# A change to a kernel

A Trainium2 kernel in Tile for eight cores. Each change is traced through the code before it is run; then its result is given, and at the end why.

## The inputs

From the reference program:

~~~python
kernel_name = 'mk_hybrid_d1_jaxref_r8_39ab5f'
~~~

The reference program's inputs, by name, type and shape, before any split over the cores:

~~~text
L0_attn_a_content: bfloat16 [4, 1024, 128]
L0_attn_a_Wq: bfloat16 [128, 128]
L0_attn_a_Wk: bfloat16 [128, 128]
L0_attn_a_Wv: bfloat16 [128, 128]
L0_attn_b_w_qkv: bfloat16 [384, 128]
L0_attn_b_w_out: bfloat16 [128, 128]
L0_attn_b_b_out: bfloat16 [128]
L0_ffn_router_w: bfloat16 [128, 8]
L0_ffn_expert_bias: bfloat16 [8]
L0_ffn_w1: bfloat16 [8, 128, 128]
L0_ffn_w2: bfloat16 [8, 128, 128]
L0_ffn_w3: bfloat16 [8, 128, 128]
L0_ffn_sw1: bfloat16 [128, 128]
L0_ffn_sw2: bfloat16 [128, 128]
L0_ffn_sw3: bfloat16 [128, 128]
~~~

## The kernel

This version passes the check below.

~~~python
import numpy as np
import concourse.bass as bass
import concourse.tile as tile
from concourse import mybir
F32 = mybir.dt.float32
BF16 = mybir.dt.bfloat16
I32 = mybir.dt.int32
U32 = mybir.dt.uint32
ALU = mybir.AluOpType
AF = mybir.ActivationFunctionType
AX = mybir.AxisListType
P = 128
H = 16
HD = 8
NE = 8
EPS = 1e-5
SCALE = HD ** -0.5
GROUPS = [list(range(8))]
def input_shard_spec():
    return {}
def _rope_table():
    inv = (1.0 / 10000.0 ** (np.arange(0, HD, 2, dtype=np.float32) / np.float32(HD))).astype(np.float32)
    t = np.arange(1024, dtype=np.float32)
    fr = t[:, None] * inv[None, :]
    c = np.cos(fr).T.astype(np.float32)
    s = np.sin(fr).T.astype(np.float32)
    cc = np.tile(np.concatenate([c, c], axis=0), (H, 1))
    ss = np.tile(np.concatenate([s, s], axis=0), (H, 1))
    return np.ascontiguousarray(np.stack([cc, ss], axis=1).reshape(P, 2, 2, 512).astype(np.float32))
def _size(shape):
    n = 1
    for d in shape[1:]:
        n *= d
    return n
class Ref:
    def __init__(self, tile, chain=(), shape=None):
        self.tile, self.chain, self.shape = tile, chain, shape
    def __getitem__(self, key):
        keys = key if isinstance(key, tuple) else (key,)
        shape = None
        if self.shape is not None:
            shape = []
            for d, k in zip(self.shape, keys + (slice(None),) * (len(self.shape) - len(keys))):
                if isinstance(k, slice):
                    shape.append(len(range(*k.indices(d))))
                elif not isinstance(k, int):
                    shape.append(1)
        return Ref(self.tile, self.chain + (("__getitem__", (key,), {}),), shape)
    def _then(self, name, shape, *a, **k):
        return Ref(self.tile, self.chain + ((name, a, k),), shape)
    def rearrange(self, *a, **k):
        return self._then("rearrange", None, *a, **k)
    def bitcast(self, *a):
        return self._then("bitcast", self.shape, *a)
    def broadcast_to(self, shape):
        return self._then("broadcast_to", list(shape), shape)
    def get(self):
        r = self.tile.real()
        for name, a, k in self.chain:
            r = getattr(r, name)(*a, **k)
        return r
class Lazy:
    def __init__(self, name, make, shape, dtype, slots=None, avail=0.0):
        self.name = name
        self.make, self.shape, self.dtype, self.slots, self.avail = make, list(shape), dtype, slots, avail
        self.obj, self.writers, self.readers, self.left, self.held = None, [], [], 0, False
    def real(self):
        if self.obj is None:
            self.obj = self.make()
        return self.obj
    def __getitem__(self, key):
        return Ref(self, (), self.shape)[key]
class Op:
    __slots__ = ("eng", "emit", "tiles", "cost", "prio", "deps", "end", "avail", "lag", "idx", "waits", "users", "what")
class Recorder:
    CROSS, SAME = 0.19, {"pe": 0.0, "act": 0.05, "dve": 0.13, "pool": 0.1, "sp": 0.1}
    def __init__(self):
        self.ops = []
        self.level = 1
        self.hold = 0.0
    def rec(self, eng, emit, reads, writes, cost, level=None, avail=0.0, lag=0.0):
        op = Op()
        op.what = " ".join(t.name for t in writes) + " <- " + " ".join(t.name for t in reads)
        op.eng, op.emit, op.cost, op.lag, op.idx = eng, emit, cost, lag, len(self.ops)
        op.prio = (self.level if level is None else level, op.idx)
        op.tiles = {id(t): t for t in (*reads, *writes)}.values()
        op.avail = max([avail, self.hold] + [t.avail for t in op.tiles])
        op.end, op.users = None, []
        deps = {}
        for t in reads:
            for w in t.writers:
                deps[w.idx] = w
        for t in writes:
            for o in t.readers:
                deps[o.idx] = o
            for w in t.writers:
                if w.eng != eng:
                    deps[w.idx] = w
        for t in op.tiles:
            t.left += 1
        for t in reads:
            t.readers.append(op)
        for t in writes:
            t.writers.append(op)
        deps.pop(op.idx, None)
        op.deps = list(deps.values())
        op.waits = len(op.deps)
        for d in op.deps:
            d.users.append(op)
        self.ops.append(op)
        return op
    def order(self):
        free = {e: 0.0 for e in self.SAME}
        cand = {e: [] for e in self.SAME}
        slots = {}
        for op in self.ops:
            if not op.waits:
                cand[op.eng].append(op)
            for t in op.tiles:
                if t.slots:
                    slots.setdefault(t.slots[0], [0.0] * t.slots[1])
        done = []
        def earliest(op):
            s = max(free[op.eng], op.avail)
            for d in op.deps:
                s = max(s, d.end + d.lag + (self.SAME[op.eng] if d.eng == op.eng else self.CROSS))
            need = {}
            for t in op.tiles:
                if t.slots and not t.held:
                    need[t.slots[0]] = need.get(t.slots[0], 0) + 1
            for tag, n in need.items():
                if len(slots[tag]) < n:
                    return None
                s = max(s, sorted(slots[tag])[n - 1])
            return s
        while len(done) < len(self.ops):
            best = None
            for e, ops in cand.items():
                starts = [(s, op) for op in ops for s in (earliest(op),) if s is not None]
                if not starts:
                    continue
                m = max(free[e], min(s for s, _ in starts)) + 0.02
                s, op = min(((s, op) for s, op in starts if s <= m), key=lambda x: x[1].prio)
                if best is None or s < best[0]:
                    best = (s, op)
            assert best is not None, "no instruction can go on"
            s, op = best
            cand[op.eng].remove(op)
            op.end = s + op.cost
            free[op.eng] = op.end
            for t in op.tiles:
                if t.slots and not t.held:
                    slots[t.slots[0]].remove(min(slots[t.slots[0]]))
                    t.held = True
                t.left -= 1
                if t.slots and not t.left:
                    slots[t.slots[0]].append(max(o.end for o in (*t.readers, *t.writers)) + self.CROSS)
            for u in op.users:
                u.waits -= 1
                if not u.waits:
                    cand[u.eng].append(u)
            done.append(op)
        self.length = max(o.end for o in done)
        return done
class Engine:
    def __init__(self, rec, name, real, cost):
        self.rec, self.name, self.real, self.cost = rec, name, real, cost
    def __getattr__(self, method):
        def call(level=None, sz=None, cost=None, also=(), **kw):
            writes = [v.tile for k, v in kw.items() if k in ("out", "accum_out") and isinstance(v, Ref)]
            reads = [v.tile for k, v in kw.items() if k not in ("out", "accum_out") and isinstance(v, Ref)]
            if cost is None:
                cost = self.cost(method, kw, sz)
            fn = getattr(self.real, method)
            def emit():
                fn(**{k: v.get() if isinstance(v, Ref) else v for k, v in kw.items()})
            return self.rec.rec(self.name, emit, [*reads, *also], writes, cost, level)
        return call
def _out_size(kw, sz):
    return sz if sz is not None else _size(kw["out"].shape)
def _pe_cost(method, kw, sz):
    ref = kw.get("rhs", kw.get("in_"))
    four = 4 if ref.tile.dtype == F32 else 1
    return 0.02 + four * 0.52e-3 * (sz or _out_size(kw, None))
def _act_cost(method, kw, sz):
    return 0.055 + 0.833e-3 * _out_size(kw, sz) + (0.1 if "accum_out" in kw else 0)
def _dve_cost(method, kw, sz):
    n = P if method == "bn_stats" else _out_size(kw, sz)
    if method == "tensor_reduce":
        n = sz or n
    ptr = any(isinstance(kw.get(k), Ref) for k in ("scalar1", "scalar"))
    fast = method == "tensor_tensor" and n >= 1024 and kw["out"].tile.dtype == BF16 and kw.get("op") == ALU.mult and sz is None
    return 0.07 + n * (0.53e-3 if fast else 1.05e-3) + (0.06 if ptr else 0)
def _pool_cost(method, kw, sz):
    return 0.15 + (1.0e-3 if method in ("affine_select", "memset") else 2.1e-3) * _out_size(kw, sz)
LIMIT = 64.0
def kernel(tc, ins, outs):
    nc = tc.nc
    out = outs[0]
    x_in = ins["L0_attn_a_content"].rearrange("b (h n) d -> b h n d", h=2)
    rtab = nc.inline_tensor(_rope_table())
    htab = nc.inline_tensor(np.repeat((np.arange(8) % 2).astype(np.float32), P).reshape(8, P, 1))
    pid = nc.sync.partition_id()
    batch, half = pid // 2, pid % 2
    vpid = nc.vector.partition_id()
    rec = Recorder()
    pe = Engine(rec, "pe", nc.tensor, _pe_cost)
    act = Engine(rec, "act", nc.scalar, _act_cost)
    vec = Engine(rec, "dve", nc.vector, _dve_cost)
    pool = Engine(rec, "pool", nc.gpsimd, _pool_cost)
    from contextlib import ExitStack
    with tc.sbuf_pool(name="cp", bufs=1) as cp, ExitStack() as st:
        def open_pools(st, s):
            return (st.enter_context(tc.sbuf_pool(name="wk" + s, bufs=3)), st.enter_context(tc.psum_pool(name="psS" + s, bufs=2)),
                    st.enter_context(tc.psum_pool(name="psY" + s, bufs=1)), st.enter_context(tc.psum_pool(name="psH" + s, bufs=3)))
        pools = list(open_pools(st, ""))
        def keep(name, shape, dt, avail=0.0):
            return Lazy(name, lambda: cp.tile(shape, dt, name=name), shape, dt, None, avail)
        def work(name, shape, dt, tag=None, bufs=3):
            tag = tag or name
            return Lazy(name, lambda: pools[0].tile(shape, dt, name=name, tag=tag, bufs=bufs), shape, dt, ("wk" + tag, bufs))
        def hps(shape, dt=F32):
            return Lazy("hps", lambda: pools[3].tile(shape, dt, name="hps", tag="hps"), shape, dt, ("hps", 3))
        def loaded(name, shape, dt, avail):
            t = keep(name, shape, dt, avail)
            return t, t.real()
        xn = []
        wa, wa_ = loaded("wa", [P, 3, P], BF16, 2.6)
        for j, n in ((1, "Wk"), (0, "Wq"), (2, "Wv")):
            nc.scalar.dma_start(out=wa_[:, j, :], in_=ins["L0_attn_a_" + n][:, :])
        for i, (hf, b) in enumerate(((half, 0), (half, 2), (1 - half, 0), (1 - half, 2))):
            t, t_ = loaded(f"xn{i}", [P, 2, P], BF16, 3.5 + 0.35 * i)
            nc.sync.dma_start(out=t_[:], in_=x_in[bass.ds(batch, 1), bass.ds(hf, 1), b * P:(b + 2) * P, :].rearrange("o q (b p) d -> p (o q b) d", p=P))
            xn.append(t)
        flag, flag_ = loaded("flag", [P, 1], F32, 5.5)
        nc.sync.dma_start(out=flag_[:], in_=htab[bass.ds(pid, 1), :, :].rearrange("o p f -> (o p) f"))
        wq_raw, wq_raw_ = loaded("wq_raw", [P, 4, P], BF16, 7.0)
        nc.sync.dma_start(out=wq_raw_[:, 0:3, :], in_=ins["L0_attn_b_w_qkv"].rearrange("(b e) d -> e b d", e=P))
        nc.sync.dma_start(out=wq_raw_[:, 3, :], in_=ins["L0_attn_b_w_out"][:, :])
        rw, rw_ = loaded("rw", [P, NE], BF16, 8.0)
        nc.sync.dma_start(out=rw_[:], in_=ins["L0_ffn_router_w"][:, :])
        ebias, ebias_ = loaded("ebias", [P, NE], F32, 16.0)
        bout, bout_ = loaded("bout", [P, P], F32, 16.0)
        w1, w1_ = loaded("w1", [P, 9, P], BF16, 14.0)
        w3, w3_ = loaded("w3", [P, 9, P], BF16, 14.0)
        w2, w2_ = loaded("w2", [P, 9, P], BF16, 14.0)
        for t_, r, sh in ((w1_, "L0_ffn_w1", "L0_ffn_sw1"), (w3_, "L0_ffn_w3", "L0_ffn_sw3"), (w2_, "L0_ffn_w2", "L0_ffn_sw2")):
            nc.sync.dma_start(out=t_[:, 8, :], in_=ins[sh][:, :])
            nc.sync.dma_start(out=t_[:, 0:8, :], in_=ins[r].rearrange("e d h -> d e h"))
        rope, rope_ = loaded("rope", [P, 2, 2, 512], F32, 18.0)
        nc.sync.dma_start(out=rope_[:, :, 0, :], in_=rtab[:, :, bass.ds(half, 1), :].rearrange("p a o t -> p a (o t)"))
        nc.sync.dma_start(out=rope_[:, :, 1, :], in_=rtab[:, :, bass.ds(1 - half, 1), :].rearrange("p a o t -> p a (o t)"))
        ones = keep("ones", [P, P], BF16)
        ident = keep("ident", [P, P], BF16)
        identf = keep("identf", [P, P], F32)
        hmask = [keep(f"hmask{i}", [P, 4, P], BF16) for i in range(4)]
        iota_e = keep("iota_e", [P, NE], F32)
        hone = keep("hone", [P, H, 1], BF16)
        rwf = keep("rwf", [P, NE], F32)
        rec.level = 0
        rec.rec("pool", lambda: nc.gpsimd.memset(ones.real()[:], 1.0), [], [ones], 0.3)
        pool.affine_select(out=ident[:], in_=ones[:], pattern=[[-1, P]], compare_op=ALU.is_equal, fill=0.0, base=0, channel_multiplier=1)
        pool.affine_select(out=hone[:], in_=ones[:, 0:H].rearrange("p (h o) -> p h o", o=1), pattern=[[-HD, H], [0, 1]], compare_op=ALU.is_ge, fill=0.0, base=0, channel_multiplier=1)
        for i in range(4):
            pool.affine_select(out=hmask[i][:], in_=hone[:, 4 * i:4 * i + 4, :].broadcast_to([P, 4, P]), pattern=[[HD, 4], [0, P]], compare_op=ALU.is_ge,
                               fill=0.0, base=HD - 1 + 4 * HD * i, channel_multiplier=-1)
        blk, blk2 = keep("blk", [P, P], BF16), keep("blk2", [P, P], BF16)
        def new_v(name, n):
            v = keep(name, [P, n, H, HD + 1], BF16)
            rec.rec("pool", lambda: nc.gpsimd.memset(v.real()[:, :, :, HD:HD + 1], 1.0), [], [v], 0.25)
            return v
        va = [new_v(f"va{c}", 2) for c in range(4)]
        rec.rec("pool", lambda: nc.gpsimd.iota(iota_e.real()[:], pattern=[[1, NE]], base=0, channel_multiplier=0, allow_small_or_imprecise_dtypes=True), [], [iota_e], 0.2)
        pool.tensor_copy(out=identf[:], in_=ident[:])
        pool.tensor_copy(out=rwf[:], in_=rw[:])
        rec.rec("pool", lambda: nc.gpsimd.dma_start(out=ebias_[:], in_=ins["L0_ffn_expert_bias"].rearrange("(o e) -> o e", o=1).broadcast_to([P, NE])), [], [], 0.8)
        rec.rec("pool", lambda: nc.gpsimd.dma_start(out=bout_[:], in_=ins["L0_attn_b_b_out"].rearrange("(o e) -> o e", o=1).broadcast_to([P, P])), [], [], 0.8)
        pool.tensor_scalar(out=w2[:], in0=w2[:], scalar1=0.5, scalar2=None, op0=ALU.mult)
        rec.level = 8
        pool.affine_select(out=blk[:].rearrange("p (h d) -> p h d", d=HD), in_=ones[:].rearrange("p (h d) -> p h d", d=HD), pattern=[[-HD, H], [0, HD]], compare_op=ALU.is_ge, fill=0.0, base=0, channel_multiplier=1, sz=P)
        pool.affine_select(out=blk2[:].rearrange("p (h d) -> p h d", d=HD), in_=blk[:].rearrange("p (h d) -> p h d", d=HD), pattern=[[HD, H], [0, HD]], compare_op=ALU.is_ge, fill=0.0, base=HD - 1, channel_multiplier=-1, sz=P)
        rec.level = 1
        def rsqrt(mv, n):
            v, y, t = (work(k, [P, n], F32) for k in ("rs_v", "rs_y", "rs_t"))
            vec.tensor_scalar(out=v[:], in0=mv[:, :, 1], scalar1=EPS, scalar2=256.0, op0=ALU.add, op1=ALU.mult)
            vec.tensor_scalar(out=y[:].bitcast(I32), in0=v[:].bitcast(I32), scalar1=1, scalar2=None, op0=ALU.logical_shift_right)
            vec.tensor_scalar(out=y[:].bitcast(I32), in0=y[:].bitcast(I32), scalar1=-1.0, scalar2=float(0x5F3759DF), op0=ALU.mult, op1=ALU.add)
            for c in (-3.0, -12.0):
                if n == 1:
                    vec.scalar_tensor_tensor(out=t[:], in0=y[:], scalar=y[:, 0:1], in1=v[:], op0=ALU.mult, op1=ALU.mult)
                else:
                    vec.tensor_tensor(out=t[:], in0=y[:], in1=y[:], op=ALU.mult)
                    vec.tensor_tensor(out=t[:], in0=t[:], in1=v[:], op=ALU.mult)
                vec.scalar_tensor_tensor(out=y[:], in0=t[:], scalar=c, in1=y[:], op0=ALU.add, op1=ALU.mult)
            return y
        def stats(blocks):
            n = len(blocks)
            mv = work("mv", [P, n, 2], F32)
            for b, x in enumerate(blocks):
                st6 = work("st6", [P, 6], F32, bufs=6)
                vec.bn_stats(out=st6[:], in_=x)
                vec.bn_aggr(out=mv[:, b, :], in_=st6[:])
            return mv, rsqrt(mv, n)
        def normalize(dst, x, mv, r, b):
            vec.tensor_scalar(out=dst, in0=x, scalar1=mv[:, b, 0:1], scalar2=r[:, b:b + 1], op0=ALU.subtract, op1=ALU.mult)
        def copy(eng, o, i, sz=None):
            if eng == "act":
                act.activation(out=o, in_=i, func=AF.Copy, sz=sz)
            else:
                vec.tensor_copy(out=o, in_=i, sz=sz)
        def normalized_T(dst, blocks, mv, r, b0, eng):
            n = len(blocks)
            pt = hps([P, n, P], BF16)
            for b, x in enumerate(blocks):
                xl = work("xl", [P, P], BF16, bufs=6)
                normalize(xl[:], x, mv, r, b0 + b)
                pe.transpose(out=pt[:, b, :], in_=xl[:], identity=ident[:])
            copy(eng, dst, pt[:].rearrange("p b t -> p (b t)"), n * P)
        big = {("q", a): [] for a in "ab"} | {("k", a): [] for a in "ab"}
        def note(which, t, n):
            m = keep(f"big_{which[0]}{which[1]}{len(big[which])}", [P, 1], F32)
            vec.tensor_reduce(out=m[:], in_=t[:], axis=AX.X, op=ALU.max, apply_absolute_value=True, sz=n, level=7)
            big[which].append(m)
        def bound(a):
            for w in "qk":
                acc, *rest = big[w, a]
                for m in rest:
                    vec.tensor_tensor(out=acc[:], in0=acc[:], in1=m[:], op=ALU.max, level=7)
            prod = keep(f"prod_{a}", [P, 1], BF16)
            vec.tensor_tensor(out=prod[:], in0=big["q", a][0][:], in1=big["k", a][0][:], op=ALU.mult, level=7)
            pb = hps([P, 1])
            pe.matmul(out=pb[:], lhsT=blk2[:], rhs=prod[:], start=True, stop=True, skip_group_check=True, level=7)
            return pb
        def q_masks(name, qsb, n):
            U = 8 // n
            res = []
            for h0 in range(0, H, U):
                qm = keep(f"{name}_{h0}", [P, U, n * P], BF16)
                for i in range(h0 // 4, (h0 + U) // 4):
                    for b in range(n):
                        vec.tensor_tensor(out=qm[:, 4 * i - h0:4 * i - h0 + 4, b * P:(b + 1) * P],
                                          in0=qsb[:, b * P:(b + 1) * P].rearrange("p (o t) -> p o t", o=1).broadcast_to([P, 4, P]),
                                          in1=hmask[i][:], op=ALU.mult, cost=0.335)
                res.append(qm)
            return res
        def mm(o, l, r, start=True, stop=True):
            pe.matmul(out=o, lhsT=l, rhs=r, start=start, stop=stop, skip_group_check=True)
        class YBank:
            def __init__(self, n):
                shape = [P, n, H, HD + 1]
                self.t = Lazy("y", lambda: pools[2].tile(shape, F32, name="y", tag="y"), shape, F32, ("y", 1))
                self.first = True
            def mm(self, b, h, d, l, r):
                nc.tensor.matmul(out=self.t.real()[:, b, h, d], lhsT=l, rhs=r, start=self.first, stop=False, skip_group_check=True)
                self.first = False
        every_d, ones_d, v_d = slice(0, HD + 1), slice(HD, HD + 1), slice(0, HD)
        def attention(yb, qm, n, keys, g0=None):
            nq = n * P
            U = 8 // n
            for kt, ks, vt, vi, kblk in keys:
                for j, h0 in enumerate(range(0, H, U)):
                    s = Lazy("s", lambda: pools[1].tile([P, U, nq], F32, name="s", tag="s"), [P, U, nq], F32, ("s", 2))
                    pt = work("pt", [P, U, nq], BF16, tag="pt", bufs=8)
                    def scores(s=s, kt=kt, ks=ks, q=qm[j]):
                        for u in range(U):
                            nc.tensor.matmul(out=s.real()[:, u, :], lhsT=kt.real()[:, ks], rhs=q.real()[:, u, :], start=True, stop=True, skip_group_check=True)
                    rec.rec("pe", scores, [kt, qm[j]], [s], 0.54, level=0)
                    act.activation(out=pt[:], in_=s[:], func=AF.Exp, scale=SCALE, level=5)
                    diag = g0 is not None and kblk is not None and g0 <= kblk < g0 + n
                    pd = None
                    if diag:
                        pd = work("pd", [P, U, P], BF16, bufs=4)
                        q0 = (kblk - g0) * P
                        pool.affine_select(out=pd[:], in_=pt[:, :, q0:q0 + P], pattern=[[0, U], [1, P]], compare_op=ALU.is_ge,
                                           fill=0.0, base=0, channel_multiplier=-1)
                    def values(pt=pt, pd=pd, vt=vt, vi=vi, kblk=kblk, h0=h0):
                        V, p_ = vt.real(), pt.real()
                        for u in range(U):
                            h = h0 + u
                            for qb in range(n):
                                l = p_[:, u, qb * P:(qb + 1) * P]
                                if g0 is None or kblk is None or kblk < g0 + qb:
                                    yb.mm(qb, h, every_d, l, V[:, vi, h, :])
                                else:
                                    yb.mm(qb, h, ones_d, l, V[:, vi, h, HD:HD + 1])
                                    if kblk == g0 + qb:
                                        yb.mm(qb, h, v_d, pd.real()[:, u, :], V[:, vi, h, 0:HD])
                    rec.rec("pe", values, [pt, vt] + ([pd] if diag else []), [yb.t], 0.21, level=6)
        def attn_norm(yb, n, dst):
            rc = work("rc", [P, n, H, 1], F32)
            vec.reciprocal(out=rc[:], in_=yb.t[:, :, :, HD:HD + 1], cost=0.07 + 0.1 * n)
            vec.tensor_tensor(out=dst.rearrange("p q (h d) -> p (q h) d", h=H),
                              in0=yb.t[:, :, :, 0:HD].rearrange("p q h d -> p (q h) d"),
                              in1=rc[:].rearrange("p q h o -> p (q h) o").broadcast_to([P, n * H, HD]), op=ALU.mult, sz=n * P)
        def ffn(x, xo, n):
            nq = n * P
            mv, r = stats([x[:, b, :] for b in range(n)])
            pt = hps([P, n, P])
            for b in range(n):
                xf = work("xf", [P, P], F32, bufs=4)
                normalize(xf[:], x[:, b, :], mv, r, b)
                pe.transpose(out=pt[:, b, :], in_=xf[:], identity=identf[:])
            xTf = work("xTf", [P, n, P], F32)
            xTh = work("xTh", [P, nq], BF16)
            vec.tensor_copy(out=xTf[:], in_=pt[:])
            vec.tensor_copy(out=xTh[:], in_=pt[:].rearrange("p b t -> p (b t)"))
            pl = hps([P, n, NE])
            for b in range(n):
                mm(pl[:, b, :], xTf[:, b, :], rwf[:])
            g = work("g", [P, n, NE], BF16)
            mx, sm = (work(k, [P, n], F32) for k in ("mx", "sm"))
            ex, exr, sel, t8, mk = (work(k, [P, n, NE], F32) for k in ("ex", "exr", "sel", "t8", "mk"))
            i8 = work("i8", [P, n, NE], U32)
            eq = work("eq", [P, n, 2, NE], F32)
            vec.tensor_reduce(out=mx[:], in_=pl[:], axis=AX.X, op=ALU.max, negate=True)
            for b in range(n):
                act.activation(out=ex[:, b, :], in_=pl[:, b, :], func=AF.Exp, bias=mx[:, b:b + 1], accum_out=sm[:, b:b + 1])
            vec.reciprocal(out=sm[:], in_=sm[:])
            for b in range(n):
                vec.scalar_tensor_tensor(out=sel[:, b, :], in0=ex[:, b, :], scalar=sm[:, b:b + 1], in1=ebias[:], op0=ALU.mult, op1=ALU.add)
                vec.max(out=t8[:, b, :], in_=sel[:, b, :])
                vec.max_index(out=i8[:, b, :], in_max=t8[:, b, :], in_values=sel[:, b, :])
                vec.tensor_scalar(out=exr[:, b, :], in0=ex[:, b, :], scalar1=sm[:, b:b + 1], scalar2=None, op0=ALU.mult)
                vec.tensor_tensor(out=eq[:, b, :, :], in0=i8[:, b, 0:2].rearrange("p (k o) -> p k o", o=1).broadcast_to([P, 2, NE]),
                                  in1=iota_e[:].rearrange("p (o e) -> p o e", o=1).broadcast_to([P, 2, NE]), op=ALU.is_equal)
            vec.tensor_tensor(out=mk[:], in0=eq[:, :, 0, :], in1=eq[:, :, 1, :], op=ALU.add)
            vec.tensor_tensor(out=g[:], in0=exr[:], in1=mk[:], op=ALU.mult)
            EG = 4 // n
            groups = [list(range(i, i + EG)) for i in range(0, 8, EG)] + [[8]]
            hid = []
            for es in groups:
                ne = len(es)
                if ne == 1:
                    ph = hps([P, 2, nq])
                    h1, h3 = ph[:, 0:1, :], ph[:, 1:2, :]
                else:
                    h1, h3 = hps([P, ne, nq])[:], hps([P, ne, nq])[:]
                for k, e in enumerate(es):
                    mm(h1[:, k, :], w1[:, e, :], xTh[:])
                th = work("th", [P, ne, nq], F32)
                act.activation(out=th[:], in_=h1, func=AF.Tanh, scale=0.5)
                for k, e in enumerate(es):
                    mm(h3[:, k, :], w3[:, e, :], xTh[:])
                a = work("a", [P, ne, nq], F32)
                vec.scalar_tensor_tensor(out=a[:], in0=th[:], scalar=1.0, in1=h1, op0=ALU.add, op1=ALU.mult)
                hh = work("hh", [P, ne, nq], BF16, bufs=10)
                vec.tensor_tensor(out=hh[:], in0=a[:], in1=h3, op=ALU.mult, sz=ne * nq)
                hid.append(hh)
            for es, hh in zip(groups[:-1], hid):
                gp = hps([P, EG, n, P])
                for k, e in enumerate(es):
                    for b in range(n):
                        pe.matmul(out=gp[:, k, b, :], lhsT=g[:, b, e:e + 1].broadcast_to([P, P]), rhs=ident[:], start=True, stop=True, skip_group_check=True, also=[hh])
                vec.tensor_tensor(out=hh[:], in0=hh[:], in1=gp[:].rearrange("p k b t -> p k (b t)"), op=ALU.mult, sz=EG * nq)
            py = hps([P, n, P])
            order = [(8, hid[-1], 0)] + [(e, hid[e // EG], e % EG) for e in range(8)]
            fresh = [True]
            for e, hh, k in order:
                for b in range(n):
                    def down(e=e, hh=hh, k=k, b=b):
                        nc.tensor.matmul(out=py.real()[:, b, :], lhsT=hh.real()[:, k, b * P:(b + 1) * P], rhs=w2.real()[:, e, :], start=fresh[0], stop=False, skip_group_check=True)
                        fresh[0] = False
                    rec.rec("pe", down, [hh, w2], [py], 0.08)
            vec.tensor_tensor(out=xo[:], in0=py[:], in1=x[:], op=ALU.add, sz=n * P)
        def fallback():
            with ExitStack() as fs:
                pools[:] = open_pools(fs, "f")
                fp = fs.enter_context(tc.sbuf_pool(name="fp", bufs=1))
                content = ins["L0_attn_a_content"]
                qtab = nc.inline_tensor(np.arange(1024, dtype=np.float32).reshape(8, P, 1))
                N = 1024
                def hold(name, shape, dt):
                    return Lazy(name, lambda: fp.tile(shape, dt, name=name), shape, dt)
                def flush():
                    ops, rec.ops = rec.ops, []
                    for op in ops:
                        op.emit()
                kpos = hold("kpos", [P, N], F32)
                qT, kT = (hold(k, [P, N], BF16) for k in ("qT", "kT"))
                V = hold("V", [P, 8, P], BF16)
                x2 = hold("fx2", [P, 8, P], F32)
                rec.ops = []
                for t in (qT, kT, V, x2):
                    rec.rec("pool", lambda t=t: nc.gpsimd.memset(t.real()[:], 0.0), [], [t], 0)
                rec.rec("pool", lambda: nc.gpsimd.iota(kpos.real()[:], pattern=[[1, N]], base=0, channel_multiplier=0, allow_small_or_imprecise_dtypes=True), [], [kpos], 0)
                flush()
                def tok(i):
                    return bass.ds(i * P, P)
                def project(x, i, rp):
                    mv, r = stats([x[:, 0, :]])
                    xT = work("fxT", [P, P], BF16)
                    normalized_T(xT[:], [x[:, 0, :]], mv, r, 0, "dve")
                    for j, dst in enumerate((qT, kT)):
                        pk = hps([P, 2, P])
                        if rp is None:
                            mm(pk[:, 0, :], wa[:, j, :], xT[:])
                            vec.tensor_copy(out=dst[:, tok(i)], in_=pk[:, 0, :], cost=0)
                        else:
                            mm(pk[:, 0, :], wT[:, j, :], xT[:])
                            mm(pk[:, 1, :], wrot[:, j, :], xT[:])
                            t1, t2 = work("ft1", [P, P], F32), work("ft2", [P, P], F32)
                            vec.tensor_tensor(out=t1[:], in0=pk[:, 0, :], in1=rp[:, 0, :], op=ALU.mult)
                            vec.tensor_tensor(out=t2[:], in0=pk[:, 1, :], in1=rp[:, 1, :], op=ALU.mult)
                            vec.tensor_tensor(out=dst[:, tok(i)], in0=t1[:], in1=t2[:], op=ALU.add, cost=0)
                    pv = hps([P, P])
                    mm(pv[:], xT[:], (wa if rp is None else wT)[:, 2, :])
                    vec.tensor_copy(out=V[:, bass.ds(i, 1), :], in_=pv[:], cost=0)
                def heads(i, at, causal):
                    qb = work("fqb", [P, P], BF16)
                    vec.tensor_copy(out=qb[:], in_=qT[:, tok(i)])
                    qp = work("fqp", [P, 1], F32)
                    if causal:
                        rec.rec("sp", lambda: nc.sync.dma_start(out=qp.real()[:], in_=qtab[bass.ds(i, 1), :, :].rearrange("o p f -> (o p) f")), [], [qp], 0)
                    for h in range(H):
                        qm = work("fqm", [P, P], BF16)
                        vec.tensor_tensor(out=qm[:], in0=qb[:], in1=hmask[h // 4][:, h % 4, :], op=ALU.mult)
                        s = Lazy("s", lambda: pools[1].tile([P, N], F32, name="s", tag="s"), [P, N], F32)
                        for k in range(2):
                            mm(s[:, k * 512:(k + 1) * 512], qm[:], kT[:, k * 512:(k + 1) * 512])
                        mx, sm, rc = (work("f" + k, [P, 1], F32) for k in ("mx", "sm", "rc"))
                        vec.tensor_reduce(out=mx[:], in_=s[:], axis=AX.X, op=ALU.max, negate=True)
                        vec.tensor_scalar(out=mx[:], in0=mx[:], scalar1=SCALE, scalar2=None, op0=ALU.mult)
                        p = work("fp", [P, N], BF16)
                        act.activation(out=p[:], in_=s[:], func=AF.Exp, scale=SCALE, bias=mx[:, 0:1], accum_out=sm[:])
                        vec.reciprocal(out=rc[:], in_=sm[:])
                        if causal:
                            pm = work("fpm", [P, N], BF16)
                            vec.scalar_tensor_tensor(out=pm[:], in0=kpos[:], scalar=qp[:, 0:1], in1=p[:], op0=ALU.is_le, op1=ALU.mult)
                            p = pm
                        pt, pts = hps([P, 8, P], BF16), work("fpt", [P, 8, P], BF16)
                        for k in range(8):
                            pe.transpose(out=pt[:, k, :], in_=p[:, k * P:(k + 1) * P], identity=ident[:])
                        vec.tensor_copy(out=pts[:], in_=pt[:])
                        y = hps([P, HD])
                        for k in range(8):
                            mm(y[:], pts[:, k, :], V[:, k, h * HD:(h + 1) * HD], start=k == 0, stop=k == 7)
                        vec.tensor_scalar(out=at[:, h * HD:(h + 1) * HD], in0=y[:], scalar1=rc[:, 0:1], scalar2=None, op0=ALU.mult)
                with tc.For_i(0, 4, 1) as b:
                    def load(i):
                        x = work("fx", [P, 1, P], BF16)
                        rec.rec("sp", lambda: nc.sync.dma_start(out=x.real()[:], in_=content[bass.ds(b, 1), tok(i), :].rearrange("o p d -> p o d")), [], [x], 0)
                        return x
                    with tc.For_i(0, 8, 1) as i:
                        project(load(i), i, None)
                        flush()
                    with tc.For_i(0, 8, 1) as i:
                        x = load(i)
                        at = work("fat", [P, P], F32)
                        heads(i, at, True)
                        x1, xo = work("fx1", [P, 1, P], F32), work("fxo", [P, 1, P], F32)
                        vec.tensor_tensor(out=x1[:, 0, :], in0=at[:], in1=x[:, 0, :], op=ALU.add)
                        ffn(x1, xo, 1)
                        vec.tensor_copy(out=x2[:, bass.ds(i, 1), :], in_=xo[:], cost=0)
                        flush()
                    with tc.For_i(0, 8, 1) as i:
                        rp, x = work("frp", [P, 2, P], F32), work("fx2b", [P, 1, P], F32)
                        rec.rec("sp", lambda: nc.sync.dma_start(out=rp.real()[:], in_=rtab.rearrange("p a o (k t) -> p a (o k) t", t=P)[:, :, bass.ds(i, 1), :].rearrange("p a k t -> p a (k t)")), [], [rp], 0)
                        vec.tensor_copy(out=x[:], in_=x2[:, bass.ds(i, 1), :])
                        project(x, i, rp)
                        flush()
                    with tc.For_i(0, 8, 1) as i:
                        at = work("fab", [P, P], BF16)
                        heads(i, at, False)
                        pt, oT = hps([P, P], BF16), work("foT", [P, P], BF16)
                        pe.transpose(out=pt[:], in_=at[:], identity=ident[:])
                        vec.tensor_copy(out=oT[:], in_=pt[:])
                        po, x, x3 = hps([P, P]), work("fx2c", [P, P], F32), work("fx3", [P, 1, P], F32)
                        mm(po[:], oT[:], wT[:, 3, :])
                        vec.tensor_tensor(out=x[:], in0=x2[:, bass.ds(i, 1), :], in1=bout[:], op=ALU.add)
                        vec.tensor_tensor(out=x3[:, 0, :], in0=po[:], in1=x[:], op=ALU.add)
                        xo = work("fxob", [P, 1, P], BF16)
                        ffn(x3, xo, 1)
                        rec.rec("sp", lambda: nc.sync.dma_start(out=out[bass.ds(b, 1), tok(i), :].rearrange("o p d -> p o d"), in_=xo.real()[:]), [xo], [], 0)
                        flush()
        CHK = [(0, 2), (2, 1), (3, 1)]
        ka = [keep(f"ka{c}", [P, 2 * P], BF16) for c in range(4)]
        own = [xn[b // 2][:, b % 2, :] for b in range(4)]
        def piece(c, mv, r, b0, eng):
            xaT = keep(f"xaT{c}", [P, 2 * P], BF16)
            normalized_T(xaT[:], [xn[c][:, b, :] for b in range(2)], mv, r, b0, eng)
            pk = hps([P, 2 * P])
            mm(pk[:], wa[:, 1, :], xaT[:])
            copy(eng, ka[c][:], pk[:])
            note(("k", "a"), ka[c], 2 * P)
            if c < 2:
                pq = hps([P, 2 * P])
                mm(pq[:], wa[:, 0, :], xaT[:])
                qsb = keep(f"qsb{c}", [P, 2 * P], BF16)
                vec.tensor_copy(out=qsb[:], in_=pq[:])
                note(("q", "a"), qsb, 2 * P)
                for k, (b0_, n) in enumerate(CHK):
                    if b0_ // 2 == c and k == 0:
                        qma[k] = q_masks(f"qma{k}", qsb[:, 0:n * P], n)
            pv = hps([P, 2, P])
            for b in range(2):
                mm(pv[:, b, :], xaT[:, b * P:(b + 1) * P], wa[:, 2, :])
            dst = va[c][:, :, :, 0:HD].rearrange("p b h d -> p (b h) d")
            src = pv[:].rearrange("p b (h d) -> p (b h) d", h=H)
            if c < 2:
                vec.tensor_copy(out=dst, in_=src, sz=2 * P)
            else:
                vec.tensor_scalar(out=dst, in0=src, scalar1=flag[:, 0:1], scalar2=None, op0=ALU.mult, sz=2 * P)
            return qsb if c < 2 else None
        qma = [None] * len(CHK)
        mv, r = stats([xn[0][:, b, :] for b in range(2)])
        qsbs = [piece(0, mv, r, 0, "act"), None]
        rec.hold = 6.6
        mv, r = stats([xn[c][:, b, :] for c in (1, 2, 3) for b in range(2)])
        qsbs[1] = piece(1, mv, r, 0, "dve")
        for c in (2, 3):
            piece(c, mv, r, 2 * c - 2, "dve")
        rec.hold = 14.0
        for k, (b0, n) in enumerate(CHK):
            if k:
                o = b0 % 2 * P
                qma[k] = q_masks(f"qma{k}", qsbs[b0 // 2][:, o:o + n * P], n)
        wT = keep("wT", [P, 4, P], BF16)
        wrot = keep("wrot", [P, 2, P], BF16)
        pw = hps([P, 4, P], BF16)
        for j in range(4):
            pe.transpose(out=pw[:, j, :], in_=wq_raw[:, j, :], identity=ident[:])
        vec.tensor_copy(out=wT[:], in_=pw[:])
        for j in range(2):
            src = wT[:, j, :].rearrange("p (h a i) -> p h a i", h=H, a=2)
            dst = wrot[:, j, :].rearrange("p (h a i) -> p h a i", h=H, a=2)
            vec.tensor_scalar(out=dst[:, :, 0, :], in0=src[:, :, 1, :], scalar1=-1.0, scalar2=None, op0=ALU.mult, sz=64)
            vec.tensor_copy(out=dst[:, :, 1, :], in_=src[:, :, 0, :], sz=64)
        rec.hold = 0.0
        rec.level = 0
        vb_t = [[new_v(f"vb{o}{c}", n) for c, (b0, n) in enumerate(CHK)] for o in range(2)]
        rec.level = 1
        kb_t = [[keep(f"kb{o}{c}", [P, n * P], BF16) for c, (b0, n) in enumerate(CHK)] for o in range(2)]
        x2 = [keep(f"x2_{c}", [P, n, P], F32) for c, (b0, n) in enumerate(CHK)]
        x2b = [keep(f"x2b_{c}", [P, n, P], F32) for c, (b0, n) in enumerate(CHK)]
        qmb = [None] * len(CHK)
        def gather(dst, src, pattern):
            def emit():
                d, s_ = dst.real(), src.real()
                with tc.collective(replica_groups=GROUPS, shared_outs=[d[:]], sems=1) as cc:
                    (recv,) = cc.sems
                    cc.remote_dma_broadcast_einops(d[:], s_[:], remote_sem=recv, repeat=pattern)
                    cc.wait_inc(recv, 16, acquire=[d[:]])
            rec.rec("pool", emit, [src], [dst], 3.6)
        def rotated(dst, xT, j, o, b0, n):
            nq = n * P
            pos = b0 * P
            pk = hps([P, 2, nq])
            mm(pk[:, 0, :], wT[:, j, :], xT[:])
            mm(pk[:, 1, :], wrot[:, j, :], xT[:])
            t1, t2 = work("t1", [P, nq], F32), work("t2", [P, nq], F32)
            vec.tensor_tensor(out=t1[:], in0=pk[:, 0, :], in1=rope[:, 0, o, pos:pos + nq], op=ALU.mult, sz=nq)
            vec.tensor_tensor(out=t2[:], in0=pk[:, 1, :], in1=rope[:, 1, o, pos:pos + nq], op=ALU.mult, sz=nq)
            vec.tensor_tensor(out=dst[:], in0=t1[:], in1=t2[:], op=ALU.add)
        def values_b(xT, o, c, n):
            pv = hps([P, n, P])
            for b in range(n):
                mm(pv[:, b, :], xT[:, b * P:(b + 1) * P], wT[:, 2, :])
            vec.tensor_copy(out=vb_t[o][c][:, :, :, 0:HD].rearrange("p b h d -> p (b h) d"), in_=pv[:].rearrange("p b (h d) -> p (b h) d", h=H), sz=n * P)
        for c, (b0, n) in enumerate(CHK):
            order = list(range(8))
            if c:
                order.remove(b0)
                order.insert(0, b0)
            yb = YBank(n)
            attention(yb, qma[c], n, [(ka[k // 2], slice((k % 2) * P, (k % 2 + 1) * P), va[k // 2], k % 2, k if k < 4 else None) for k in order], g0=b0)
            at = work("at", [P, n, P], F32)
            attn_norm(yb, n, at[:])
            x1 = work("x1", [P, n, P], F32)
            for b in range(n):
                vec.tensor_tensor(out=x1[:, b, :], in0=at[:, b, :], in1=own[b0 + b], op=ALU.add)
            ffn(x1, x2[c], n)
            mv, r = stats([x2[c][:, b, :] for b in range(n)])
            xbT = keep(f"xbT{c}", [P, n * P], BF16)
            normalized_T(xbT[:], [x2[c][:, b, :] for b in range(n)], mv, r, 0, "dve")
            every = keep(f"every{c}", [P, 8, n * P], BF16)
            gather(every, xbT, "R p f -> S p R f")
            rotated(kb_t[0][c], xbT, 1, 0, b0, n)
            qsb = work("qsb", [P, n * P], BF16)
            rotated(qsb, xbT, 0, 0, b0, n)
            note(("q", "b"), qsb, n * P)
            note(("k", "b"), kb_t[0][c], n * P)
            values_b(xbT, 0, c, n)
            qmb[c] = q_masks(f"qmb{c}", qsb, n)
            xoT = keep(f"xoT{c}", [P, n * P], BF16)
            vec.tensor_copy(out=xoT[:], in_=every[:].rearrange("p (a b) t -> p a b t", b=2)[:, bass.ds(vpid // 2, 1), bass.ds(1 - vpid % 2, 1), :].rearrange("p a b t -> p (a b t)"))
            rotated(kb_t[1][c], xoT, 1, 1, b0, n)
            note(("k", "b"), kb_t[1][c], n * P)
            values_b(xoT, 1, c, n)
            pool.tensor_tensor(out=x2b[c][:], in0=x2[c][:], in1=bout[:].rearrange("p (o d) -> p o d", o=1).broadcast_to([P, n, P]), op=ALU.add)
        xo_all = [keep(f"xo{c}", [P, n * P + (0 if c else 2)], BF16) for c, (b0, n) in enumerate(CHK)]
        for i, a in enumerate("ab"):
            pb = bound(a)
            vec.tensor_scalar(out=xo_all[0][:, CHK[0][1] * P + i:CHK[0][1] * P + i + 1], in0=pb[:], scalar1=SCALE, scalar2=LIMIT, op0=ALU.mult, op1=ALU.is_le, level=7)
        rows = out.rearrange("b n d -> (b n) d").rearrange("(r k p) d -> k p r d", r=8, p=P)
        for c, (b0, n) in enumerate(CHK):
            yb = YBank(n)
            attention(yb, qmb[c], n, [(kb_t[o][kc], slice(b * P, (b + 1) * P), vb_t[o][kc], b, None)
                                      for kc in range(len(CHK)) for o in range(2) for b in range(CHK[kc][1])])
            at = work("atb", [P, n, P], BF16)
            attn_norm(yb, n, at[:])
            pt = hps([P, n, P], BF16)
            for b in range(n):
                pe.transpose(out=pt[:, b, :], in_=at[:, b, :], identity=ident[:])
            oT = work("oT", [P, n, P], BF16)
            vec.tensor_copy(out=oT[:], in_=pt[:])
            po = hps([P, n, P])
            x3 = work("x3", [P, n, P], F32)
            for b in range(n):
                mm(po[:, b, :], oT[:, b, :], wT[:, 3, :])
            vec.tensor_tensor(out=x3[:], in0=po[:], in1=x2b[c][:], op=ALU.add)
            xo = xo_all[c]
            ffn(x3, xo[:, 0:n * P].rearrange("p (b f) -> p b f", b=n), n)
            every2 = keep(f"every2_{c}", [P, 8] + xo.shape[1:], BF16)
            gather(every2, xo, "R p f -> S p R f")
            for b in range(n):
                rec.rec("sp", lambda b=b, e=every2, b0=b0: nc.sync.dma_start(out=rows[b0 + b], in_=e.real()[:, :, b * P:(b + 1) * P]), [every2], [], 1.5)
            if not c:
                pc = hps([1, 8, 2])
                pe.matmul(out=pc[:], lhsT=ones[:, 0:1], rhs=every2[:, :, n * P:n * P + 2], start=True, stop=True, skip_group_check=True, level=7, sz=16)
                low, bad = keep("low", [1, 1], F32), keep("bad", [1, 1], I32)
                vec.tensor_reduce(out=low[:], in_=pc[:], axis=AX.XY, op=ALU.min, sz=16, level=7)
                vec.tensor_scalar(out=bad[:], in0=low[:], scalar1=P - 0.5, scalar2=None, op0=ALU.is_lt, level=7)
        order = rec.order()
        with tc.manual_schedule():
            for op in order:
                op.emit()
        st.close()
        unsafe = nc.values_load(bad.real()[:], min_val=0, max_val=1)
        with tc.If(unsafe > 0):
            fallback()
~~~

## The check

Each version is built for the chip and then run in the instruction-level simulator with its race detector on. The run must end, and the outputs must be finite and agree with the reference within bounds. A version can fail by a data race, a semaphore race, a deadlock, NaN or inf, wrong values, a read of memory that it has not written, or a refusal by the build. The simulator fills memory that was never written with NaN and refuses most reads of bytes that still belong to an earlier tile. Tile gives a tile its slot at its first write; tiles of one tag take their slots in the order in which the code first writes them, while other ready work may be reordered; a deadlock over slots is found when the kernel is built. The race detector takes semaphore waits and drains, with what follows from them, as order. Queue order serves between TensorE's matmuls and transposes, except in the row-tile case below; on another engine it does not order a compute instruction's write after an earlier compute instruction's read, whatever the distance. It also counts as data races, when nothing orders them, two engines on one PSUM bank and 32-partition quadrant, reads included; two matmuls from different row tiles of one tiling mode into one bank and quadrant; and two Pool instructions in which different Q7 cores both read or both write the same 16 partitions, the cores being counted from each operand's start partition. A wait on an engine's compute instruction covers its earlier compute instructions. Most reads of SBUF or PSUM bytes last written under another tensor's name are refused, padding included.

## Change 1, to the kernel above

~~~diff
--- before.py
+++ after.py
@@ -10,6 +10,8 @@
 AF = mybir.ActivationFunctionType
 AX = mybir.AxisListType
 P = 128
+SUM_S = 1e-10
+SUM_R = 1e20
 H = 16
 HD = 8
 NE = 8
@@ -264,7 +266,6 @@
         for i in range(4):
             pool.affine_select(out=hmask[i][:], in_=hone[:, 4 * i:4 * i + 4, :].broadcast_to([P, 4, P]), pattern=[[HD, 4], [0, P]], compare_op=ALU.is_ge,
                                fill=0.0, base=HD - 1 + 4 * HD * i, channel_multiplier=-1)
-        blk, blk2 = keep("blk", [P, P], BF16), keep("blk2", [P, P], BF16)
         def new_v(name, n):
             v = keep(name, [P, n, H, HD + 1], BF16)
             rec.rec("pool", lambda: nc.gpsimd.memset(v.real()[:, :, :, HD:HD + 1], 1.0), [], [v], 0.25)
@@ -276,9 +277,6 @@
         rec.rec("pool", lambda: nc.gpsimd.dma_start(out=ebias_[:], in_=ins["L0_ffn_expert_bias"].rearrange("(o e) -> o e", o=1).broadcast_to([P, NE])), [], [], 0.8)
         rec.rec("pool", lambda: nc.gpsimd.dma_start(out=bout_[:], in_=ins["L0_attn_b_b_out"].rearrange("(o e) -> o e", o=1).broadcast_to([P, P])), [], [], 0.8)
         pool.tensor_scalar(out=w2[:], in0=w2[:], scalar1=0.5, scalar2=None, op0=ALU.mult)
-        rec.level = 8
-        pool.affine_select(out=blk[:].rearrange("p (h d) -> p h d", d=HD), in_=ones[:].rearrange("p (h d) -> p h d", d=HD), pattern=[[-HD, H], [0, HD]], compare_op=ALU.is_ge, fill=0.0, base=0, channel_multiplier=1, sz=P)
-        pool.affine_select(out=blk2[:].rearrange("p (h d) -> p h d", d=HD), in_=blk[:].rearrange("p (h d) -> p h d", d=HD), pattern=[[HD, H], [0, HD]], compare_op=ALU.is_ge, fill=0.0, base=HD - 1, channel_multiplier=-1, sz=P)
         rec.level = 1
         def rsqrt(mv, n):
             v, y, t = (work(k, [P, n], F32) for k in ("rs_v", "rs_y", "rs_t"))
@@ -316,21 +314,6 @@
                 normalize(xl[:], x, mv, r, b0 + b)
                 pe.transpose(out=pt[:, b, :], in_=xl[:], identity=ident[:])
             copy(eng, dst, pt[:].rearrange("p b t -> p (b t)"), n * P)
-        big = {("q", a): [] for a in "ab"} | {("k", a): [] for a in "ab"}
-        def note(which, t, n):
-            m = keep(f"big_{which[0]}{which[1]}{len(big[which])}", [P, 1], F32)
-            vec.tensor_reduce(out=m[:], in_=t[:], axis=AX.X, op=ALU.max, apply_absolute_value=True, sz=n, level=7)
-            big[which].append(m)
-        def bound(a):
-            for w in "qk":
-                acc, *rest = big[w, a]
-                for m in rest:
-                    vec.tensor_tensor(out=acc[:], in0=acc[:], in1=m[:], op=ALU.max, level=7)
-            prod = keep(f"prod_{a}", [P, 1], BF16)
-            vec.tensor_tensor(out=prod[:], in0=big["q", a][0][:], in1=big["k", a][0][:], op=ALU.mult, level=7)
-            pb = hps([P, 1])
-            pe.matmul(out=pb[:], lhsT=blk2[:], rhs=prod[:], start=True, stop=True, skip_group_check=True, level=7)
-            return pb
         def q_masks(name, qsb, n):
             U = 8 // n
             res = []
@@ -354,6 +337,7 @@
                 nc.tensor.matmul(out=self.t.real()[:, b, h, d], lhsT=l, rhs=r, start=self.first, stop=False, skip_group_check=True)
                 self.first = False
         every_d, ones_d, v_d = slice(0, HD + 1), slice(HD, HD + 1), slice(0, HD)
+        oks = []
         def attention(yb, qm, n, keys, g0=None):
             nq = n * P
             U = 8 // n
@@ -386,9 +370,14 @@
                                     if kblk == g0 + qb:
                                         yb.mm(qb, h, v_d, pd.real()[:, u, :], V[:, vi, h, 0:HD])
                     rec.rec("pe", values, [pt, vt] + ([pd] if diag else []), [yb.t], 0.21, level=6)
-        def attn_norm(yb, n, dst):
+        def attn_norm(yb, n, dst, name):
             rc = work("rc", [P, n, H, 1], F32)
             vec.reciprocal(out=rc[:], in_=yb.t[:, :, :, HD:HD + 1], cost=0.07 + 0.1 * n)
+            both, most, ok = work("both", [P, n, H, 1], F32), work("most", [P, 1], F32), keep(f"ok_{name}", [P, 1], F32)
+            vec.scalar_tensor_tensor(out=both[:], in0=yb.t[:, :, :, HD:HD + 1], scalar=SUM_S, in1=rc[:], op0=ALU.mult, op1=ALU.add, level=7, sz=n * H)
+            vec.tensor_reduce(out=most[:], in_=both[:], axis=AX.XYZ, op=ALU.add, level=7, sz=n * H)
+            vec.tensor_scalar(out=ok[:], in0=most[:], scalar1=SUM_R, scalar2=None, op0=ALU.is_le, level=7)
+            oks.append(ok)
             vec.tensor_tensor(out=dst.rearrange("p q (h d) -> p (q h) d", h=H),
                               in0=yb.t[:, :, :, 0:HD].rearrange("p q h d -> p (q h) d"),
                               in1=rc[:].rearrange("p q h o -> p (q h) o").broadcast_to([P, n * H, HD]), op=ALU.mult, sz=n * P)
@@ -581,13 +570,11 @@
             pk = hps([P, 2 * P])
             mm(pk[:], wa[:, 1, :], xaT[:])
             copy(eng, ka[c][:], pk[:])
-            note(("k", "a"), ka[c], 2 * P)
             if c < 2:
                 pq = hps([P, 2 * P])
                 mm(pq[:], wa[:, 0, :], xaT[:])
                 qsb = keep(f"qsb{c}", [P, 2 * P], BF16)
                 vec.tensor_copy(out=qsb[:], in_=pq[:])
-                note(("q", "a"), qsb, 2 * P)
                 for k, (b0_, n) in enumerate(CHK):
                     if b0_ // 2 == c and k == 0:
                         qma[k] = q_masks(f"qma{k}", qsb[:, 0:n * P], n)
@@ -664,7 +651,7 @@
             yb = YBank(n)
             attention(yb, qma[c], n, [(ka[k // 2], slice((k % 2) * P, (k % 2 + 1) * P), va[k // 2], k % 2, k if k < 4 else None) for k in order], g0=b0)
             at = work("at", [P, n, P], F32)
-            attn_norm(yb, n, at[:])
+            attn_norm(yb, n, at[:], f"a{c}")
             x1 = work("x1", [P, n, P], F32)
             for b in range(n):
                 vec.tensor_tensor(out=x1[:, b, :], in0=at[:, b, :], in1=own[b0 + b], op=ALU.add)
@@ -677,27 +664,22 @@
             rotated(kb_t[0][c], xbT, 1, 0, b0, n)
             qsb = work("qsb", [P, n * P], BF16)
             rotated(qsb, xbT, 0, 0, b0, n)
-            note(("q", "b"), qsb, n * P)
-            note(("k", "b"), kb_t[0][c], n * P)
             values_b(xbT, 0, c, n)
             qmb[c] = q_masks(f"qmb{c}", qsb, n)
             xoT = keep(f"xoT{c}", [P, n * P], BF16)
             vec.tensor_copy(out=xoT[:], in_=every[:].rearrange("p (a b) t -> p a b t", b=2)[:, bass.ds(vpid // 2, 1), bass.ds(1 - vpid % 2, 1), :].rearrange("p a b t -> p (a b t)"))
             rotated(kb_t[1][c], xoT, 1, 1, b0, n)
-            note(("k", "b"), kb_t[1][c], n * P)
             values_b(xoT, 1, c, n)
             pool.tensor_tensor(out=x2b[c][:], in0=x2[c][:], in1=bout[:].rearrange("p (o d) -> p o d", o=1).broadcast_to([P, n, P]), op=ALU.add)
-        xo_all = [keep(f"xo{c}", [P, n * P + (0 if c else 2)], BF16) for c, (b0, n) in enumerate(CHK)]
-        for i, a in enumerate("ab"):
-            pb = bound(a)
-            vec.tensor_scalar(out=xo_all[0][:, CHK[0][1] * P + i:CHK[0][1] * P + i + 1], in0=pb[:], scalar1=SCALE, scalar2=LIMIT, op0=ALU.mult, op1=ALU.is_le, level=7)
+        low = keep("low", [1, len(CHK)], F32)
+        xo_all = [keep(f"xo{c}", [P, n * P + 1], BF16) for c, (b0, n) in enumerate(CHK)]
         rows = out.rearrange("b n d -> (b n) d").rearrange("(r k p) d -> k p r d", r=8, p=P)
         for c, (b0, n) in enumerate(CHK):
             yb = YBank(n)
             attention(yb, qmb[c], n, [(kb_t[o][kc], slice(b * P, (b + 1) * P), vb_t[o][kc], b, None)
                                       for kc in range(len(CHK)) for o in range(2) for b in range(CHK[kc][1])])
             at = work("atb", [P, n, P], BF16)
-            attn_norm(yb, n, at[:])
+            attn_norm(yb, n, at[:], f"b{c}")
             pt = hps([P, n, P], BF16)
             for b in range(n):
                 pe.transpose(out=pt[:, b, :], in_=at[:, b, :], identity=ident[:])
@@ -714,12 +696,16 @@
             gather(every2, xo, "R p f -> S p R f")
             for b in range(n):
                 rec.rec("sp", lambda b=b, e=every2, b0=b0: nc.sync.dma_start(out=rows[b0 + b], in_=e.real()[:, :, b * P:(b + 1) * P]), [every2], [], 1.5)
-            if not c:
-                pc = hps([1, 8, 2])
-                pe.matmul(out=pc[:], lhsT=ones[:, 0:1], rhs=every2[:, :, n * P:n * P + 2], start=True, stop=True, skip_group_check=True, level=7, sz=16)
-                low, bad = keep("low", [1, 1], F32), keep("bad", [1, 1], I32)
-                vec.tensor_reduce(out=low[:], in_=pc[:], axis=AX.XY, op=ALU.min, sz=16, level=7)
-                vec.tensor_scalar(out=bad[:], in0=low[:], scalar1=P - 0.5, scalar2=None, op0=ALU.is_lt, level=7)
+            for ok in oks[:-1]:
+                vec.tensor_tensor(out=oks[-1][:], in0=oks[-1][:], in1=ok[:], op=ALU.mult, level=7)
+            vec.tensor_copy(out=xo[:, n * P:n * P + 1], in_=oks[-1][:], level=7)
+            oks.clear()
+            pc = hps([1, 8])
+            pe.matmul(out=pc[:], lhsT=ones[:, 0:1], rhs=every2[:, :, n * P], start=True, stop=True, skip_group_check=True, level=7, sz=8)
+            vec.tensor_reduce(out=low[:, c:c + 1], in_=pc[:], axis=AX.X, op=ALU.min, sz=8, level=7)
+        lowest, bad = keep("lowest", [1, 1], F32), keep("bad", [1, 1], I32)
+        vec.tensor_reduce(out=lowest[:], in_=low[:], axis=AX.X, op=ALU.min, sz=4, level=7)
+        vec.tensor_scalar(out=bad[:], in0=lowest[:], scalar1=P - 0.5, scalar2=None, op0=ALU.is_lt, level=7)
         order = rec.order()
         with tc.manual_schedule():
             for op in order:
~~~

### Trace

1. The hunks, in order.
 - Constants: `SUM_S`, `SUM_R` added.
 - `blk`, `blk2` and their two Pool `affine_select`s removed, with `rec.level = 8`.
 - `note` and `bound` removed, with `big_*`, `prod_*` and the `pb` use of `hps`.
 - `oks = []` added.
 - `attn_norm` gains `name`, work tags `both` and `most`, a kept `ok_{name}` [P, 1] F32, and three level 7 VectorE instructions.
 - `note` calls removed in `piece` and in the first-layer loop; names `a{c}` and `b{c}` passed.
 - `low` becomes [1, 3]; every `xo{c}` becomes [P, n*P + 1] where only `xo0` had two extra columns; the pre-loop writes of those columns are gone.
 - After each `gather(every2, xo, ...)`: product of the `oks`, copy into `xo[:, n * P:n * P + 1]`, a ones matmul to `pc` [1, 8], a min into `low[:, c:c + 1]`. After the loop: `lowest`, `bad`.

2. Removed names. Does anything still use `blk2`, `note`, `bound` or `big`? `fallback` calls `stats`, `normalized_T`, `ffn` and `hmask`, none of them. `ones` stays for `lhsT=ones[:, 0:1]`. `LIMIT` is merely unused. The level 8 was followed by `rec.level = 1`, which stays. No semaphore goes with the removed blocks, since the recorder derives its edges from tile reads and writes. Closed.

3. `attn_norm` operands. `both` is `scalar_tensor_tensor` with in0 `yb.t[:, :, :, HD:HD + 1]` in PSUM, an immediate scalar, and in1 `rc[:]` in SBUF. The Trainium skill's PSUM page allows at most one PSUM tensor input on VectorE, and there is one. The output is F32 in SBUF. `rc` is written by the reciprocal just before, and the recorder puts that writer in `deps`. `most` sums [P, n, H, 1] over XYZ into [P, 1] F32, so the accumulation is fp32. `ok` becomes 1.0 or 0.0. Each is written before its reader: `both` before `most`, `most` before `ok`. Closed.

4. Does the extra level 7 reader of `y` block its single slot? `y` has slots ("y", 1), released when `t.left` reaches 0. `both` is ready once `rc` is, and the next `y` user waits until it has run. `both` depends on no later bank, so `order()` can always take it. `rc` with 3 slots and `most` with 3 slots drain the same way. No cycle.

5. Values of the test. A sum s of exponentials gives 1e-10*s + 1/s. For ordinary s between 1 and 1e6 this is at most about 1, and 32 such terms for n = 2 (16 for n = 1) stay far below 1e20. `ok` = 1.0. Closed.

6. The list `oks`. The first loop appends `a0`, `a1`, `a2`. In the second loop at c = 0 `attn_norm` appends `b0`, so `oks[:-1]` holds three and the product goes into `ok_b0`; then `oks.clear()`. At c = 1 the list is [`b1`], with no product; at c = 2 it is [`b2`]. All are written before use. Closed.

7. Last column of `xo`: who writes it before it is read? For c = 0, n = 2, `xo0` is [P, 257]. `ffn(x3, xo[:, 0:n * P]...)` writes columns 0 to 255. The next recorded instruction is `gather(every2, xo, "R p f -> S p R f")`, whose emit sends `s_[:]`, all 257 columns. Only after it and the row stores does the code record `vec.tensor_copy(out=xo[:, n * P:n * P + 1], in_=oks[-1][:], level=7)`. Can `rec.order()` hoist that copy over the gather?

8. `rec` runs at recording time. At the gather, `reads` = [xo], and `deps` takes `t.writers`, which then holds only the ffn add; the gather is appended to `xo.readers`. At the copy, `writes` = [xo], and `for o in t.readers: deps[o.idx] = o` makes the gather a dependence of the copy. `op.waits` must reach 0 before the copy becomes a candidate, so the copy comes after the gather on every schedule. In the earlier version the two flag columns of `xo_all[0]` were written by `tensor_scalar` recorded before the loop, hence before the gather. Those lines are removed, and no other line writes column 256.

9. Middle and last trips: c = 1 and c = 2 have n = 1, `xo` [P, 129], columns 0 to 127 from ffn, column 128 unwritten at the gather. Each tile is a separate `keep` in `cp` with bufs=1 and its own name, so no earlier trip has filled it. All three gathers read 128 partitions of one never written bf16 element each, on every core.

10. Could `every2` hide the hole? The collective copies the whole of `xo`, so `every2[:, :, n * P]` receives whatever those bytes hold. The matmul into `pc` reads exactly that column. Memory never written is NaN in the simulator, so if the copy is not refused, NaN is what the matmul into `pc` reads. Either way the origin is a read of unwritten bytes by the gather.

11. A second question at the same place: does the later copy race with the sends that still read `xo`? The emitted wait is `cc.wait_inc(recv, 16, acquire=[d[:]])`, which concerns received data. How the builder orders a local overwrite after its own outgoing read is not in the printed lines. It stays open, and it comes after the read in step 10.

12. Remaining places. `pc` is [1, 8] F32, output of one matmul with K = 128, M = 1, N = 8, in one bank. `every2[:, :, n * P]` drops the last dim, giving [P, 8] with step 257 or 129 elements along the free dimension; bf16 at a 2-byte multiple meets the element alignment the Trainium skill's SBUF page gives. `low` [1, 3] gets all three columns, and the recorder gives `lowest` all three writers as deps. `bad` is I32 from `is_lt` on F32, as earlier. Row stores take columns b*P to (b+1)*P, inside n*P. Growth of space is small: a few bytes per tile. Closed.

13. Weighing. The gather's read of column n*P before any write is certain, met first at c = 0. The possible overwrite race of step 11 is later and unsettled. NaN in `pc` is only a consequence. The forecast is a failure by reading memory never written, with NaN the second way the same fault could be reported.

Verdict before the run: it reads memory that it has not written, or goes out of bounds (chance of passing: 4 in 100).

### Result

The version read memory that it had not written, or went out of bounds.

~~~text
concourse.bass_interp.WorkerFailure: Worker process crashed during simulation: 1 (exit code 1)
Worker 1 raised RuntimeError: Attempt to read data for sbuf tensor xo0_3323 (id: 443) accessed memory that's partially uninitialized
~~~

## Trying a fix

Steps 7 to 9 found it: `xo0_3323` (id 443), which Worker 1 could not read, is `xo0`, 257 columns wide, with column 256 unwritten at the gather. The flag product and copy must be recorded before each gather, for `xo1` and `xo2` too.

~~~diff
--- before.py
+++ after.py
@@ -693,12 +693,12 @@
             xo = xo_all[c]
             ffn(x3, xo[:, 0:n * P].rearrange("p (b f) -> p b f", b=n), n)
-            every2 = keep(f"every2_{c}", [P, 8] + xo.shape[1:], BF16)
-            gather(every2, xo, "R p f -> S p R f")
-            for b in range(n):
-                rec.rec("sp", lambda b=b, e=every2, b0=b0: nc.sync.dma_start(out=rows[b0 + b], in_=e.real()[:, :, b * P:(b + 1) * P]), [every2], [], 1.5)
             for ok in oks[:-1]:
                 vec.tensor_tensor(out=oks[-1][:], in0=oks[-1][:], in1=ok[:], op=ALU.mult, level=7)
             vec.tensor_copy(out=xo[:, n * P:n * P + 1], in_=oks[-1][:], level=7)
             oks.clear()
+            every2 = keep(f"every2_{c}", [P, 8] + xo.shape[1:], BF16)
+            gather(every2, xo, "R p f -> S p R f")
+            for b in range(n):
+                rec.rec("sp", lambda b=b, e=every2, b0=b0: nc.sync.dma_start(out=rows[b0 + b], in_=e.real()[:, :, b * P:(b + 1) * P]), [every2], [], 1.5)
             pc = hps([1, 8])
             pe.matmul(out=pc[:], lhsT=ones[:, 0:1], rhs=every2[:, :, n * P], start=True, stop=True, skip_group_check=True, level=7, sz=8)
~~~

With the copy recorded first, it is among `xo`'s writers when the gather is recorded, so all 257 or 129 columns are written before they are sent. The late overwrite of step 11 disappears with it. No tile, slot or semaphore is added, and the flags depend on nothing behind the gather, so no cycle arises. What remains is a fault in the flag matmul or the odd row widths that the first failure hid; a pass is likely. Chance of passing: 88 in 100.

The patched version passed the check.

The run confirms that the reordered lines build, run and agree with the reference within bounds; the patched version was not run on a chip. The patch cures the fault, for `xo1` and `xo2` too, and keeps the new test. It gives up the gather running ahead of the flag work: each gather now waits for the level 7 instructions that make `ok`. The result does not show whether `fallback()` was entered, so that arm is not proven. The printed code shows no other place to mend.

## Why change 1 failed

The rule that decides the case is that most reads of memory never written are refused, this gather's read of `xo` among them; it comes from the stated check. In the kernel before the change, the two flag columns of `xo_all[0]` were written by lines recorded before the loop, so the gather depended on them, and `xo1` and `xo2` had no flag column.

On a chip (not run) the gather would send stale bytes as the safety flag. `low` would then rest on garbage: the fallback could run needlessly, or a false flag be missed. The data columns themselves are written, so outputs are harmed only if the flag misleads.

The trace in hindsight. The forecast before the first run was right, and by the right cause. Steps 7 and 8 decided it, and step 9 rightly extended it to the later trips. Recounted: widths 257, 129 and 129, and the three `oks` multiplied at c = 0, all hold. Step 11 left a doubt about the copy overwriting `xo` after the sends; the results do not settle it, and the patched version does not have it, since there the copy is recorded before the gather. Step 10's NaN path was not reached, because the read was refused first. Step 12's few bytes per tile leave out `both`, which takes 128 bytes per partition for n = 2 in each of its three slots; this does not bear on the failure.

To carry over. When a flag column is moved into a buffer that is sent whole, check that its write is recorded before the send: a dependency recorder that works at recording time turns a late write into one that must follow the read.
